# A change to a kernel

A Trainium2 kernel in raw Bass. Each change is traced through the code before it is run; then its result is given, and at the end why.

## The reference

~~~python
import numpy as np
import jax
import jax.numpy as jnp
def _softmax(x, axis=-1):
    return jax.nn.softmax(x, axis=axis)
def _gelu(x):
    return jax.nn.gelu(x, approximate=True)
def _silu(x):
    return jax.nn.silu(x)
def _sigmoid(x):
    return jax.nn.sigmoid(x)
def _layernorm(x, axis=-1, eps=1e-05):
    m = jnp.mean(x, axis=axis, keepdims=True)
    v = jnp.var(x, axis=axis, keepdims=True)
    return (x - m) / jnp.sqrt(v + eps)
def _scatter_add(tgt, idx, src, axis=0):
    return tgt.at[idx].add(src)
def _segment_sum(src, seg, n):
    return jax.ops.segment_sum(src, seg, n)
kernel_name = 'mk_adj_preln_d1_adj_r2_e39c36'
def setup_inputs(seed: int=0):
    np.random.seed(seed)
    _w = jnp.asarray
    def _rec_inputs():
        import jax
        import jax.numpy as jnp
        _gk = jax.random.key(seed)
        x = -0.0005207 + 1.001 * jax.random.normal(jax.random.fold_in(_gk, 1), (4096, 128), jnp.float32)
        _w = (1.0 + jnp.arange(4096, dtype=jnp.float32)) ** (-0.5)
        _w = _w / _w.mean()
        _pij = jnp.clip(0.00390625 * _w[:, None] * _w[None, :], 0.0, 1.0)
        _a = jax.random.uniform(jax.random.fold_in(_gk, 2), (4096, 4096)) < _pij
        adj = _a.astype(jnp.int32)
        return (x, adj)
    x, adj = _rec_inputs()
    def _L0_gnn_setup():
        import jax, jax.numpy as jnp
        import numpy as np
        ALPHA = 0.2
        NEG_INF = -9000000000000000.0
        key = jax.random.key(seed)
        k1, k2, k3, k4 = jax.random.split(key, 4)
        N, F_in, F_out = (4096, 128, 128)
        x = jax.random.normal(k1, (N, F_in), dtype=jnp.float32)
        adj = jax.random.randint(k2, (N, N), 0, 2, dtype=jnp.int32)
        W = jax.random.normal(k3, (F_in, F_out), dtype=jnp.float32) * (1.0 / np.sqrt(F_in))
        a = jax.random.normal(k4, (2 * F_out, 1), dtype=jnp.float32) * 0.05
        return {'x': x, 'adj': adj, 'W': W, 'a': a}
    _L0_gnn_all = _L0_gnn_setup()
    _L0_gnn_in = {k: v for k, v in _L0_gnn_all.items() if k in ('W', 'a')}
    del _L0_gnn_all
    return {'x': x, 'adj': adj, 'L0_gnn_W': _L0_gnn_in['W'], 'L0_gnn_a': _L0_gnn_in['a']}
def reference(x, adj, L0_gnn_W, L0_gnn_a):
    import jax
    import jax.numpy as jnp
    def _L0_gnn_ref(x, adj, W, a):
        import jax, jax.numpy as jnp
        import numpy as np
        ALPHA = 0.2
        NEG_INF = -9000000000000000.0
        h = x @ W
        F_out = h.shape[1]
        a1 = a[:F_out, 0]
        a2 = a[F_out:, 0]
        s1 = h @ a1
        s2 = h @ a2
        e = jax.nn.leaky_relu(s1[:, None] + s2[None, :], negative_slope=ALPHA)
        scores = jnp.where(adj > 0, e, NEG_INF)
        attention = jax.nn.softmax(scores, axis=1)
        h_prime = attention @ h
        return jax.nn.elu(h_prime)
    h = jnp.maximum(_layernorm(x, axis=-1), 0.0)
    x = x + _L0_gnn_ref(h, adj, L0_gnn_W, L0_gnn_a)
    return x
_drawn_inputs = setup_inputs
def setup_inputs(seed=0):
    import zlib
    import numpy as np
    out = dict(_drawn_inputs(seed))
    spreads = {}
    factors = {}
    for name, (base, spread) in spreads.items():
        noise = np.random.default_rng([zlib.crc32(name.encode()), seed]).standard_normal(out[name].shape)
        drawn = base * np.exp(spread * noise) if base else spread * noise
        out[name] = jnp.asarray(drawn.astype(out[name].dtype))
    for name, factor in factors.items():
        out[name] = (out[name] * factor).astype(out[name].dtype)
    return out
~~~

## The kernel

This version passes the check below. Lines that stand in the diff are not repeated here, as marked.

~~~python
import concourse.bass as bass
from concourse import mybir
from contextlib import ExitStack
def gat_kernel(nc: bass.Bass, x: bass.AP, adj: bass.AP, adjT: bass.AP, W: bass.AP, wT: bass.AP, a: bass.AP,
               out: bass.AP):
    import math
    fp32 = mybir.dt.float32
    fp16 = mybir.dt.float16
    bf16 = mybir.dt.bfloat16
    i32 = mybir.dt.int32
    ALU = mybir.AluOpType
    ACT = mybir.ActivationFunctionType
    AX = mybir.AxisListType
    P = 128
    N, F = x.shape
    T = N // P
    GT = 4
    G = T // GT
    GC = GT * P
    CT = 8
    C = T // CT
    ST = 8
    S = T // ST
    SC = ST * P
    HB = ST // 2
    PB = 2
    Q = T // PB
    PC = PB * SC
    R = 8
    MR = 4
    WR = 8
    D = F + 1
    EPS = 1e-5
    SLOPE = 0.2
    NEG = -9000000000000000.0
    LIFT = 2.0 ** 96
# ... lines 37 to 42 stand in the diff
    x_v = x.rearrange("(p t) f -> p t f", p=P)
    out_v = out.rearrange("(p t) f -> p t f", p=P)
    adj_v = adj.rearrange("(p t) n -> t p n", p=P)
    ctx = ExitStack()
    with ctx:
        def sb(name, shape, dt=fp32):
            return ctx.enter_context(nc.sbuf_tensor(name, shape, dt))
        def sem(name):
            return ctx.enter_context(nc.semaphore(name))
        xs = sb("xs", [P, T, F])
        ww = sb("ww", [P, F + 2])
        wT_sb = sb("wT_sb", [P, F])
        a_sb = sb("a_sb", [P, 2])
        ident = sb("ident", [P, P])
        ones = sb("ones", [P, P])
        bst = sb("bst", [P, T, 6])
# ... lines 59 to 64 stand in the diff
        rest = sb("rest", [P, D])
        hsum_part = sb("hsum_part", [P, 3, D], bf16)
        hsum_rows = sb("hsum_rows", [96, D], bf16)
# ... lines 68 to 77 stand in the diff
        flag = sb("flag", [P, 1], i32)
        cqf = sb("cqf", [P, 2, T])
        cqp = sb("cqp", [P, 2, T])
        vf = sb("vf", [P, T])
        cp = sb("cp", [P, N])
        gf = sb("gf", [P, 2, GT, D])
        gs = sb("gs", [P, T, 2 * D], fp16)
        ring = sb("ring", [P, R, PC], i32)
        mask = sb("mask", [P, MR, PC], bf16)
        w = sb("w", [P, WR, SC])
        XN = 4
        xn = w[:, 0:2, :].rearrange("p b (g k f) -> p (b g) k f", g=2, k=GT)
        yT = w[:, 2, :].rearrange("p (g n) -> p g n", g=2)
        acc = sb("acc", [P, ST, D])
        rt = sb("rt", [P, ST])
        res = sb("res", [P, ST, F])
        en = sb("en", [P, ST, F])
        late = w[:, 7, :]
        row_adj = ring[:, 0:2, :].rearrange("p k n -> p (k n)")
        scores = w[:, 0:4, :].rearrange("p b n -> p (b n)")
        penalty = ring[:, 2:4, :].rearrange("p k n -> p (k n)").bitcast(fp32)
        scores_t = scores.rearrange("p (q t) -> p t q", t=T)
        s2_bc = cp[:, :]
        s2_bc_t = cp[:, :].rearrange("p (q t) -> p t q", t=T)
        probs_T = late[:, 0:GC]
        g_hp = late[:, GC:GC + F]
        g_en = late[:, GC + F:GC + 2 * F]
        g_res = late[:, GC + 2 * F:GC + 3 * F]
        g_cols = late[:, GC + 3 * F:GC + 3 * F + 4]
        neg_max, den = g_cols[:, 0:1], g_cols[:, 1:2]
        ps = ctx.enter_context(nc.psum_tensor("ps", [P, 8, 512], fp32))
        cqp16 = cqp[:, :, :].bitcast(fp16).rearrange("p c (n h) -> p c n h", h=2)
        w16 = [w[:, k, :].bitcast(fp16).rearrange("p (n h) -> p n h", h=2) for k in range(WR)]
        x_in = [sem(f"x_in{c}") for c in range(C)]
# ... lines 112 to 117 stand in the diff
        ww_ready = sem("ww_ready")
        norm_ready = sem("norm_ready")
        dve_step = sem("dve_step")
        act_step = sem("act_step")
        pool_step = sem("pool_step")
        var_ready = sem("var_ready")
        std_ready = sem("std_ready")
        rstd_ready = sem("rstd_ready")
        xn_pool = sem("xn_pool")
        xn_dve = sem("xn_dve")
        xT_ready = sem("xT_ready")
        yT_ready = sem("yT_ready")
        h_mm = sem("h_mm")
        h_ready = sem("h_ready")
        ysum_ready = sem("ysum_ready")
        hsum_mm = sem("hsum_mm")
        hsum_ready = sem("hsum_ready")
# ... lines 135 to 143 stand in the diff
        cq_hi = sem("cq_hi")
        cq_ready = sem("cq_ready")
        c_turned = sem("c_turned")
        c_act = sem("c_act")
        c_dve = sem("c_dve")
        gf_ready = sem("gf_ready")
        g_hi = sem("g_hi")
        g_ready = sem("g_ready")
        mask_ready = sem("mask_ready")
        w_ready = sem("w_ready")
        w_used = sem("w_used")
        acc_done = sem("acc_done")
        hi_copied = sem("hi_copied")
        acc_ready = sem("acc_ready")
        fin_step = sem("fin_step")
        min_ready = sem("min_ready")
        en_ready = sem("en_ready")
        res_ready = sem("res_ready")
        gen_col = sem("gen_col")
        gen_row = sem("gen_row")
        gen_s2 = sem("gen_s2")
        gen_adj = sem("gen_adj")
        gen_step = sem("gen_step")
        gen_scores = sem("gen_scores")
        gen_probs = sem("gen_probs")
        gen_turned = sem("gen_turned")
        gen_copied = sem("gen_copied")
        gen_num = sem("gen_num")
        gen_min = sem("gen_min")
        gen_exp = sem("gen_exp")
        gen_res = sem("gen_res")
        gen_out = sem("gen_out")
        block = ctx.enter_context(nc.Block())
        def chosen(eng):
            eng.wait_ge(flag_ready, 1)
            return eng.value_load(flag[0:1, 0:1], min_val=0, max_val=1)
        @block.sync
        def _(sp):
            for c in range(C):
                sp.dma_start(xs[:, c * CT:(c + 1) * CT, :], x_v[:, c * CT:(c + 1) * CT, :]).then_inc(x_in[c], 16)
            for k in range(R):
                sp.dma_start(ring[:, k, :], adjT[k]).then_inc(adj_in[k], 16)
            general = chosen(sp)
            with sp.If(general == 0):
                with sp.Fori(1, S * Q // R) as r:
# ... lines 189 to 194 stand in the diff
                sp.dma_start(row_adj, adj_v[0]).then_inc(gen_adj, 16)
                with sp.Fori(1, T) as t:
                    sp.wait_ge(gen_scores, t)
                    sp.dma_start(row_adj, adj_v[t]).then_inc(gen_adj, 16)
        @block.gpsimd
        def _(pool):
            nc.gpsimd.memset(ident[:, :], 0.0).then_inc(ident_zero, 1)
            pool.wait_ge(ident_zero, 1)
            nc.gpsimd.affine_select(out=ident[:, :], in_=ident[:, :], compare_op=ALU.not_equal, fill=1.0,
                                    base=0, pattern=[[-1, P]], channel_multiplier=1).then_inc(ident_ready, 1)
            nc.gpsimd.memset(ones[:, :], 1.0)
# ... lines 206 to 218 stand in the diff
                    pool.wait_ge(g_ready, u - 1)
                for k in range(GT):
                    t = u * GT + k
                    last = nc.gpsimd.tensor_scalar(gf[:, u % 2, k, :], hs[:, t, 0:D], vf[:, t:t + 1], GSCALE,
                                                   ALU.mult, ALU.mult)
                last.then_inc(gf_ready, 1)
                pool.wait_ge(g_hi, u + 1)
# ... lines 226 to 232 stand in the diff
                for u in range(1, G):
                    g_unit(u)
                pool.wait_ge(hsum_ready, 1)
                steps = [0]
                def step(ins):
                    steps[0] += 1
                    ins.then_inc(pool_step, 1)
                    pool.wait_ge(pool_step, steps[0])
                step(nc.gpsimd.tensor_copy(hsum_part[:, 0, :], hsum[:, :]))
                step(nc.gpsimd.tensor_tensor(rest[:, :], hsum[:, :], hsum_part[:, 0, :], ALU.subtract))
                step(nc.gpsimd.tensor_copy(hsum_part[:, 1, :], rest[:, :]))
                step(nc.gpsimd.tensor_tensor(rest[:, :], rest[:, :], hsum_part[:, 1, :], ALU.subtract))
                step(nc.gpsimd.tensor_copy(hsum_part[:, 2, :], rest[:, :]))
# ... lines 246 to 255 stand in the diff
                    pool.dma_start(out_v[:, bass.ds(t, 1), :], g_res.unsqueeze(1)).then_inc(gen_out, 16)
                pool.wait_ge(gen_out, 16 * T)
        @block.tensor
        def _(pe):
            def turn(g):
                pe.wait_ge(xn_pool, g + 1)
                pe.wait_ge(xn_dve, g + 1)
                if g >= 2:
                    pe.wait_ge(yT_ready, g - 1)
# ... lines 265 to 273 stand in the diff
                if g + 1 < G:
                    turn(g + 1)
                pe.wait_ge(yT_ready, g + 1)
                if g >= 2:
                    pe.wait_ge(h_ready, g - 1)
                for k in range(GT):
                    last = nc.tensor.matmul(ps[:, 2 + 2 * (g % 2) + k // 2, (k % 2) * 256:(k % 2) * 256 + F + 2],
                                            yT[:, g % 2, k * P:(k + 1) * P], ww[:, :], start=True, stop=True)
# ... lines 282 to 294 stand in the diff
                    last = nc.tensor.transpose(ps[:, g, k * P:(k + 1) * P], cqp[:, 0, t:t + 1].to_broadcast([P, P]),
                                               ident[:, :])
                last.then_inc(c_turned, 1)
            pe.wait_ge(ysum_ready, 1)
# ... lines 299 to 306 stand in the diff
                        pe.wait_ge(g_ready, jb // GT + 1)
                    if first and jb == T - 1:
                        pe.wait_ge(hrows_ready, 1)
                    pe.wait_ge(w_ready, s * T + (jb + 1))
                    for i in range(ST):
                        if jb == 0 and not first and i % HB == 0:
                            pe.wait_ge(acc_ready, (s - 1) * 2 + (i // HB + 1))
                        hi = w16[jb % WR][:, i * P:(i + 1) * P, 1]
                        lo = w16[jb % WR][:, i * P:(i + 1) * P, 0]
                        nc.tensor.matmul(ps[:, i, 0:2 * D], hi, gs[:, jb, :], start=(jb == 0), stop=False)
                        if jb == T - 1:
                            nc.tensor.matmul(ps[:, i, 0:D], tiny[:, :], hsum_rows[:, :], start=False, stop=False)
                        last = nc.tensor.matmul(ps[:, i, 0:D], lo, gs[:, jb, 0:D], start=False,
                                                stop=(jb == T - 1))
                        if jb == T - 1 and i % HB == HB - 1:
                            last.then_inc(acc_done, 1)
                    if jb < T - 1:
                        last.then_inc(w_used, 1)
            general = chosen(pe)
            with pe.If(general == 0):
                super_tile(0, True)
                with pe.Fori(1, S) as s:
                    super_tile(s, False)
            with pe.If(general == 1):
                with pe.Fori(0, T) as t:
                    pe.wait_ge(gen_col, t + 1)
                    nc.tensor.matmul(ps[:, 0, 0:P], square[:, :], ident[:, :], start=True, stop=True).then_inc(gen_row, 1)
                with pe.Fori(0, T) as t:
                    pe.wait_ge(gen_probs, t + 1)
                    for g in range(G):
                        for k in range(GT):
                            last = nc.tensor.transpose(ps[:, 0, k * P:(k + 1) * P], scores_t[:, g * GT + k, :],
                                                       ident[:, :])
                        last.then_inc(gen_turned, 1)
                        pe.wait_ge(gen_copied, t * G + (g + 1))
                        for k in range(GT):
                            j = g * GT + k
                            last = nc.tensor.matmul(ps[:, 1, 0:F], probs_T[:, k * P:(k + 1) * P], hs[:, j, 0:F],
                                                    start=(j == 0), stop=(j == T - 1))
                    last.then_inc(gen_num, 1)
        @block.scalar
        def _(act):
            act.dma_start(wT_sb[:, :], wT).then_inc(w_in, 16)
            act.dma_start(ww[:, 0:F], W).then_inc(w_in, 16)
            act.dma_start(a_sb[:, :], a).then_inc(w_in, 16)
            def deviations(c):
                act.wait_ge(var_ready, c + 1)
                nc.scalar.activation(std[:, c * CT:(c + 1) * CT], mv[:, c * CT:(c + 1) * CT, 1], ACT.Sqrt,
                                     bias=EPS).then_inc(std_ready, 1)
            def read_h(g):
# ... lines 357 to 365 stand in the diff
                if g >= 2:
                    act.wait_ge(h_mm, g - 1)
                nc.scalar.activation(yT[:, g % 2, :], ps[:, g % 2, :], ACT.Relu,
                                     accum_out=ysum[:, g:g + 1]).then_inc(yT_ready, 1)
# ... lines 370 to 379 stand in the diff
                                 scale=SLOPE - 1.0).then_inc(act_step, 1)
            act.wait_ge(act_step, 1)
            nc.scalar.mul(cqp16[:, :, :, 1], cqf[:, :, :], TRUNC).then_inc(cq_hi, 1)
            nc.scalar.activation(vf[:, :], sc[:, :, 1], ACT.Exp, bias=neg_m2[:, :]).then_inc(v_ready, 1)
# ... lines 384 to 417 stand in the diff
                pieces(0, True)
                with act.Fori(1, S) as s:
                    pieces(s, False)
                copy_high(S - 1)
                exponential(S - 1)
            with act.If(general == 1):
                with act.Fori(0, T) as t:
                    act.wait_ge(gen_scores, t + 1)
                    nc.scalar.activation(scores, scores, ACT.Exp, bias=neg_max, accum_out=den).then_inc(gen_probs, 1)
                    for g in range(G):
                        act.wait_ge(gen_turned, t * G + (g + 1))
                        nc.scalar.copy(probs_T, ps[:, 0, :]).then_inc(gen_copied, 1)
                    act.wait_ge(gen_min, t + 1)
                    nc.scalar.activation(g_en, g_en, ACT.Exp).then_inc(gen_exp, 1)
        @block.vector
        def _(dve):
            steps = [0]
            def step(ins):
# ... lines 436 to 501 stand in the diff
                    dve.wait_ge(mask_ready, s * Q + (q + 1))
                if jb >= WR:
                    dve.wait_ge(w_used, s * (T - 1) + (jb - WR + 1))
                elif not first and jb < WR - 1:
                    dve.wait_ge(w_used, (s - 1) * (T - 1) + (T - WR + jb + 1))
                elif not first:
                    dve.wait_ge(acc_done, s * 2)
                nc.vector.scalar_tensor_tensor(
                    w[:, jb % WR, :], cp[:, bass.ds(s * SC, SC)], cqp[:, 1, jb:jb + 1],
                    mask[:, q % MR, (jb % PB) * SC:(jb % PB + 1) * SC], ALU.max, ALU.min).then_inc(w_ready, 1)
# ... lines 512 to 540 stand in the diff
            general = chosen(dve)
            with dve.If(general == 0):
                blocks(0, True)
# ... lines 544 to 549 stand in the diff
                    nc.vector.tensor_copy(square[:, :], sc[:, bass.ds(t, 1), 1].to_broadcast([P, P])).then_inc(gen_col, 1)
                    dve.wait_ge(gen_row, t + 1)
                    nc.vector.tensor_copy(s2_bc_t[:, bass.ds(t, 1), :],
                                          ps[:, 0, 0:P].unsqueeze(1)).then_inc(gen_s2, 1)
                    dve.wait_ge(gen_s2, t + 1)
                STEPS = 7
                def row_tile(t, first):
                    done = [0]
                    def gstep(ins):
                        done[0] += 1
                        ins.then_inc(gen_step, 1)
                        dve.wait_ge(gen_step, t * STEPS + done[0])
                    dve.wait_ge(gen_adj, 16 * (t + 1))
                    nc.vector.tensor_scalar(penalty, row_adj, 0.0, NEG, ALU.is_le, ALU.mult)
                    gstep(nc.vector.tensor_scalar(scores, s2_bc, sc[:, bass.ds(t, 1), 0], None, ALU.add))
                    gstep(nc.vector.scalar_tensor_tensor(scores, scores, SLOPE, scores, ALU.mult, ALU.max))
                    gstep(nc.vector.tensor_tensor(scores, scores, penalty, ALU.add))
                    gstep(nc.vector.reduce_max(g_cols[:, 2:3], scores, AX.X))
                    nc.vector.tensor_scalar(neg_max, g_cols[:, 2:3], -1.0, None, ALU.mult).then_inc(gen_scores, 1)
                    dve.wait_ge(gen_probs, t + 1)
                    gstep(nc.vector.reciprocal(g_cols[:, 3:4], den))
                    dve.wait_ge(gen_num, t + 1)
                    if not first:
                        dve.wait_ge(gen_out, 16 * t)
                    gstep(nc.vector.tensor_scalar(g_hp, ps[:, 1, 0:F], g_cols[:, 3:4], None, ALU.mult))
                    nc.vector.tensor_scalar(g_en, g_hp, 0.0, None, ALU.min).then_inc(gen_min, 1)
                    dve.wait_ge(gen_exp, t + 1)
                    gstep(nc.vector.scalar_tensor_tensor(g_hp, g_hp, 0.0, g_en, ALU.max, ALU.add))
                    nc.vector.scalar_tensor_tensor(g_res.unsqueeze(1), g_hp.unsqueeze(1), -1.0,
                                                   xs[:, bass.ds(t, 1), :], ALU.add, ALU.add).then_inc(gen_res, 1)
                row_tile(0, True)
                with dve.Fori(1, T) as t:
                    row_tile(t, False)
    return nc
def kernel(x, adj, L0_gnn_W, L0_gnn_a):
    import numpy as _np
    import concourse.bacc as _bacc
    from concourse import mybir as _mybir
    from concourse.bass_utils import run_bass_kernel_spmd as _run
    nc = _bacc.Bacc("TRN2", target_bir_lowering=False, num_devices=1)
    x, adj, W, a = (_np.asarray(v) for v in (x, adj, L0_gnn_W, L0_gnn_a))
    blocks = adj.reshape(128, 4, 8, 128, 16, 2).transpose(1, 4, 3, 5, 2, 0).reshape(64, 128, 2048)
    arrays = {
        "x": _np.ascontiguousarray(x),
        "adj": _np.ascontiguousarray(adj),
        "adjT": _np.ascontiguousarray(blocks),
        "W": _np.ascontiguousarray(W),
        "wT": _np.ascontiguousarray(W.T),
        "a": _np.ascontiguousarray(a.reshape(2, 128).T),
    }
    args = [nc.dram_tensor(f"in_{n}", v.shape, _mybir.dt.from_np(v.dtype), kind="ExternalInput").ap()
            for n, v in arrays.items()]
    args.append(nc.dram_tensor("out", x.shape, _mybir.dt.float32, kind="ExternalOutput").ap())
    gat_kernel(nc, *args)
    r = _run(nc, [{f"in_{n}": v for n, v in arrays.items()}], core_ids=[0])
    return r.results[0]["out"]
~~~

## The check

Each version is built for the chip and then run in the instruction-level simulator with its race detector on. The run must end, and the outputs must be finite and agree with the reference within bounds. A version can fail by a data race, a semaphore race, a deadlock, NaN or inf, wrong values, a read of memory that it has not written, or a refusal by the build. The simulator fills memory that was never written with NaN and refuses most reads of bytes that still belong to an earlier tile. The race detector takes semaphore waits and drains, with what follows from them, as order. Queue order serves between TensorE's matmuls and transposes, except in the row-tile case below; on another engine it does not order a compute instruction's write after an earlier compute instruction's read, whatever the distance. It also counts as data races, when nothing orders them, two engines on one PSUM bank and 32-partition quadrant, reads included; two matmuls from different row tiles of one tiling mode into one bank and quadrant; and two Pool instructions in which different Q7 cores both read or both write the same 16 partitions, the cores being counted from each operand's start partition. A wait on an engine's compute instruction covers its earlier compute instructions. Most reads of SBUF or PSUM bytes last written under another tensor's name are refused, padding included.

## Change 1, to the kernel above

~~~diff
--- before.py
+++ after.py
@@ -37,6 +37,7 @@
     LOGTOP = 12 * math.log(2.0)
     GSCALE = 1024.0
     TRUNC = 1.0 - 2.0 ** -11
+    WARM = 24
     TINY = 2.0 ** -80
     WINDOW = -100.0
     NORM2_MAX, NORM2_MIN = 30.0, 2.0 ** -8
@@ -59,6 +60,7 @@
         mv = sb("mv", [P, T, 2])
         std = sb("std", [P, T])
         rstd = sb("rstd", [P, T])
+        shift = sb("shift", [P, T])
         ysum = sb("ysum", [P, G + 1])
         square = sb("square", [P, P])
         hsum = sb("hsum", [P, D])
@@ -68,10 +70,9 @@
         tiny = sb("tiny", [96, P], bf16)
         hs = sb("hs", [P, T, F + 2])
         sc = sb("sc", [P, T, 2])
-        st = sb("st", [P, 4])
-        m5 = sb("m5", [P, 1])
-        diag = sb("diag", [4, 4])
-        mx = sb("mx", [P, 4])
+        st = sb("st", [P, 3])
+        m5 = sb("m5", [P, 3])
+        mx = sb("mx", [P, 3])
         bias_cq = sb("bias_cq", [P, 1])
         neg_m2 = sb("neg_m2", [P, 1])
         viol = sb("viol", [P, 4])
@@ -112,6 +113,7 @@
         w_in = sem("w_in")
         adj_in = [sem(f"adj_in{k}") for k in range(R)]
         out_done = sem("out_done")
+        last_out = sem("last_out")
         ident_zero = sem("ident_zero")
         ident_ready = sem("ident_ready")
         wa_mm = sem("wa_mm")
@@ -135,9 +137,12 @@
         hrows_ready = sem("hrows_ready")
         st_ready = sem("st_ready")
         st_t = sem("st_t")
-        diag_ready = sem("diag_ready")
+        max_ready = sem("max_ready")
         mx_mm = sem("mx_mm")
         bias_ready = sem("bias_ready")
+        bn_step = sem("bn_step")
+        mx_read = sem("mx_read")
+        ones_col = sem("ones_col")
         flag_ready = sem("flag_ready")
         ones_ready = sem("ones_ready")
         v_ready = sem("v_ready")
@@ -189,9 +194,15 @@
                     for k in range(R):
                         sp.wait_ge(mask_ready, r * R + (k - R + 1))
                         sp.dma_start(ring[:, k, :], adjT[r * R + k]).then_inc(adj_in[k], 16)
+                for half in range(2):
+                    sp.wait_ge(res_ready, (S - 1) * 2 + half + 1)
+                    t = (S - 1) * ST + half * HB
+                    sp.dma_start(out_v[:, t:t + HB, :], res[:, half * HB:(half + 1) * HB, :]).then_inc(last_out, 16)
+                sp.wait_ge(last_out, 32)
             with sp.If(general == 1):
                 for k in range(R):
                     sp.wait_ge(adj_in[k], 16)
+                sp.wait_ge(mask_ready, 2)
                 sp.dma_start(row_adj, adj_v[0]).then_inc(gen_adj, 16)
                 with sp.Fori(1, T) as t:
                     sp.wait_ge(gen_scores, t)
@@ -206,13 +217,13 @@
             nc.gpsimd.memset(tiny[:, :], TINY / 32)
             nc.gpsimd.memset(hsum[:, F:D], float(N)).then_inc(ones_ready, 1)
             for g in range(G):
-                pool.wait_ge(rstd_ready, g // 2 + 1)
+                pool.wait_ge(rstd_ready, 2 * (g // 2 + 1))
                 if g >= XN:
                     pool.wait_ge(xT_ready, g - XN + 1)
                 for k in range(GT - 1):
                     t = g * GT + k
-                    last = nc.gpsimd.tensor_scalar(xn[:, g % XN, k, :], xs[:, t, :], mv[:, t, 0:1],
-                                                   rstd[:, t:t + 1], ALU.subtract, ALU.mult)
+                    last = nc.gpsimd.tensor_scalar(xn[:, g % XN, k, :], xs[:, t, :], rstd[:, t:t + 1],
+                                                   shift[:, t:t + 1], ALU.mult, ALU.add)
                 last.then_inc(xn_pool, 1)
             def g_unit(u):
                 if u >= 2:
@@ -226,7 +237,7 @@
                 nc.gpsimd.tensor_tensor(gs[:, u * GT:(u + 1) * GT, D:2 * D], gf[:, u % 2, :, :],
                                         gs[:, u * GT:(u + 1) * GT, 0:D], ALU.subtract).then_inc(g_ready, 1)
             pool.wait_ge(v_ready, 1)
-            pool.wait_ge(cq_ready, 1)
+            pool.wait_ge(ones_col, 1)
             g_unit(0)
             general = chosen(pool)
             with pool.If(general == 0):
@@ -246,10 +257,10 @@
                 for k in range(3):
                     last = nc.gpsimd.tensor_copy(hsum_rows[32 * k:32 * k + 32, :], hsum_part[32 * k:32 * k + 32, k, :])
                 last.then_inc(hrows_ready, 1)
-                with pool.Fori(0, S) as s:
-                    pool.wait_ge(res_ready, s + 1)
+                with pool.Fori(0, S - 1) as s:
+                    pool.wait_ge(res_ready, s * 2 + 2)
                     pool.dma_start(out_v[:, bass.ds(s * ST, ST), :], res[:, :, :]).then_inc(out_done, 16)
-                pool.wait_ge(out_done, 16 * S)
+                pool.wait_ge(out_done, 16 * (S - 1))
             with pool.If(general == 1):
                 with pool.Fori(0, T) as t:
                     pool.wait_ge(gen_res, t + 1)
@@ -265,9 +276,11 @@
                 for k in range(GT):
                     last = nc.tensor.transpose(ps[:, g % 2, k * P:(k + 1) * P], xn[:, g % XN, k, :], ident[:, :])
                 last.then_inc(xT_ready, 1)
+            pe.wait_ge(ident_ready, 1)
+            for k in range(WARM):
+                nc.tensor.transpose(ps[:, 7, 0:P], ident[:, :], ident[:, :])
             pe.wait_ge(w_in, 48)
             nc.tensor.matmul(ps[:, 7, 0:2], wT_sb[:, :], a_sb[:, :], start=True, stop=True).then_inc(wa_mm, 1)
-            pe.wait_ge(ident_ready, 1)
             turn(0)
             pe.wait_ge(ww_ready, 1)
             for g in range(G):
@@ -282,13 +295,13 @@
                 last.then_inc(h_mm, 1)
             pe.wait_ge(st_ready, 1)
             pe.wait_ge(norm_ready, 1)
-            nc.tensor.transpose(ps[0:4, 0, 0:P], st[:, :], ident[:, :]).then_inc(st_t, 1)
-            pe.wait_ge(diag_ready, 1)
-            pe.wait_ge(ones_ready, 1)
-            nc.tensor.matmul(ps[:, 6, 0:4], ones[0:4, :], diag[:, :], start=True, stop=True).then_inc(mx_mm, 1)
+            nc.tensor.transpose(ps[0:3, 6, 0:P], st[:, :], ident[:, :]).then_inc(st_t, 1)
+            pe.wait_ge(max_ready, 1)
+            nc.tensor.matmul(ps[:, 7, 0:3], m5[0:3, 0:1].to_broadcast([3, P]), ident[0:3, 0:3], start=True,
+                             stop=True).then_inc(mx_mm, 1)
             pe.wait_ge(cq_ready, 1)
             pe.wait_ge(h_ready, G)
-            pe.wait_ge(bias_ready, 1)
+            pe.wait_ge(mx_read, 1)
             for g in range(G):
                 for k in range(GT):
                     t = g * GT + k
@@ -299,8 +312,8 @@
             pe.wait_ge(c_dve, 1)
             nc.tensor.matmul(ps[:, 0, 0:F], square[:, :], ww[:, 0:F], start=True, stop=True).then_inc(hsum_mm, 1)
             pe.wait_ge(hsum_ready, 1)
-            pe.wait_ge(c_dve, 2)
-            pe.wait_ge(c_act, 6)
+            pe.wait_ge(c_dve, 4)
+            pe.wait_ge(c_act, 4)
             def super_tile(s, first):
                 for jb in range(T):
                     if first and jb % GT == 0:
@@ -357,9 +370,15 @@
                 act.wait_ge(h_mm, g + 1)
                 v = ps[:, 2 + 2 * (g % 2):4 + 2 * (g % 2), :].rearrange("p b (k c) -> p (b k) c", k=2)
                 nc.scalar.copy(hs[:, g * GT:(g + 1) * GT, :], v[:, :, 0:F + 2]).then_inc(h_ready, 1)
+            def sanitise(s, q, first):
+                act.wait_ge(adj_in[q % R], 16 * (s * (Q // R) + (q // R + 1)))
+                if not (first and q < MR):
+                    act.wait_ge(w_ready, (s * Q + (q - MR + 1)) * PB)
+                nc.scalar.activation(mask[:, q % MR, :], ring[:, q % R, :], ACT.Relu,
+                                     scale=LIFT).then_inc(mask_ready, 1)
             deviations(0)
             act.wait_ge(w_in, 48)
-            nc.scalar.activation(square[:, :], wT_sb[:, :], ACT.Square, accum_out=st[:, 3:4]).then_inc(norm_ready, 1)
+            nc.scalar.activation(square[:, :], wT_sb[:, :], ACT.Square, accum_out=st[:, 2:3]).then_inc(norm_ready, 1)
             deviations(1)
             for g in range(G):
                 act.wait_ge(xT_ready, g + 1)
@@ -370,10 +389,11 @@
                 if g % 2 == 0 and g // 2 + 2 < C:
                     deviations(g // 2 + 2)
                 if g == 4:
-                    nc.scalar.activation(m5[0:1, :], std[0:1, 0:1], ACT.Exp, scale=0.0)
+                    nc.scalar.activation(rt[0:1, 0:1], std[0:1, 0:1], ACT.Exp, scale=0.0)
                 if g >= 1:
                     read_h(g - 1)
             read_h(G - 1)
+            sanitise(0, 0, True)
             act.wait_ge(bias_ready, 1)
             nc.scalar.activation(cqf[:, 0, :], sc[:, :, 0], ACT.Exp, bias=bias_cq[:, :], scale=1.0 - SLOPE)
             nc.scalar.activation(cqf[:, 1, :], sc[:, :, 1], ACT.Exp, bias=bias_cq[:, :],
@@ -384,34 +404,32 @@
             def g_high(u):
                 act.wait_ge(gf_ready, u + 1)
                 nc.scalar.copy(gs[:, u * GT:(u + 1) * GT, 0:D], gf[:, u % 2, :, :]).then_inc(g_hi, 1)
-            def sanitise(s, q, first):
-                act.wait_ge(adj_in[q % R], 16 * (s * (Q // R) + (q // R + 1)))
-                if not (first and q < MR):
-                    act.wait_ge(w_ready, (s * Q + (q - MR + 1)) * PB)
-                nc.scalar.activation(mask[:, q % MR, :], ring[:, q % R, :], ACT.Relu,
-                                     scale=LIFT).then_inc(mask_ready, 1)
-            for g in range(1, G):
+            for g in range(1, G, 2):
                 act.wait_ge(c_turned, g + 1)
-                if g < 7:
-                    nc.scalar.copy(cp[:, g * GC:(g + 1) * GC], ps[:, g, :]).then_inc(c_act, 1)
+                nc.scalar.copy(cp[:, g * GC:(g + 1) * GC], ps[:, g, :]).then_inc(c_act, 1)
                 if g == 1:
                     g_high(0)
+                if g == 5:
+                    sanitise(0, 1, True)
             def copy_high(s):
                 for half in range(2):
                     act.wait_ge(acc_done, s * 2 + (half + 1))
                     b = half * HB
                     nc.scalar.copy(acc[:, b:b + HB, :], ps[:, b:b + HB, 0:D]).then_inc(hi_copied, 1)
             def exponential(s):
-                act.wait_ge(min_ready, s + 1)
-                nc.scalar.activation(en[:, :, :], en[:, :, :], ACT.Exp).then_inc(en_ready, 1)
+                for half in range(2):
+                    b = half * HB
+                    act.wait_ge(min_ready, s * 2 + (half + 1))
+                    nc.scalar.activation(en[:, b:b + HB, :], en[:, b:b + HB, :], ACT.Exp).then_inc(en_ready, 1)
             def pieces(s, first):
                 for q in range(Q):
                     if first and q % 2 == 1 and q // 2 + 1 < G:
                         g_high(q // 2 + 1)
-                    sanitise(s, q, first)
+                    if not first or q >= 2:
+                        sanitise(s, q, first)
                     if q == 1 and not first:
                         copy_high(s - 1)
-                    if q == 4 and not first:
+                    if q == 3 and not first:
                         exponential(s - 1)
             general = chosen(act)
             with act.If(general == 0):
@@ -436,66 +454,72 @@
                 steps[0] += 1
                 ins.then_inc(dve_step, 1)
                 dve.wait_ge(dve_step, steps[0])
-            def stats(c):
+            def moments(c):
                 dve.wait_ge(x_in[c], 16)
                 for t in range(c * CT, (c + 1) * CT):
-                    last = nc.vector.bn_stats(bst[:, t, :], xs[:, t, :])
-                step(last)
+                    nc.vector.bn_stats(bst[:, t, :], xs[:, t, :]).then_inc(bn_step, 1)
+            def aggregate(c):
+                dve.wait_ge(bn_step, (c + 1) * CT)
                 for t in range(c * CT, (c + 1) * CT):
                     last = nc.vector.bn_aggr(mv[:, t, :], bst[:, t, :])
                 last.then_inc(var_ready, 1)
             def normalise(c):
+                cols = slice(c * CT, (c + 1) * CT)
                 dve.wait_ge(std_ready, c + 1)
-                nc.vector.reciprocal(rstd[:, c * CT:(c + 1) * CT], std[:, c * CT:(c + 1) * CT]).then_inc(rstd_ready, 1)
-                dve.wait_ge(rstd_ready, c + 1)
+                nc.vector.reciprocal(rstd[:, cols], std[:, cols]).then_inc(rstd_ready, 1)
+                dve.wait_ge(rstd_ready, 2 * c + 1)
+                nc.vector.scalar_tensor_tensor(shift[:, cols], mv[:, cols, 0], -1.0, rstd[:, cols], ALU.mult,
+                                               ALU.mult).then_inc(rstd_ready, 1)
                 for g in (2 * c, 2 * c + 1):
                     if g >= XN:
                         dve.wait_ge(xT_ready, g - XN + 1)
                     t = g * GT + GT - 1
                     nc.vector.tensor_scalar(xn[:, g % XN, GT - 1, :], xs[:, t, :], mv[:, t, 0:1],
                                             rstd[:, t:t + 1], ALU.subtract, ALU.mult).then_inc(xn_dve, 1)
-            stats(0)
-            stats(1)
-            normalise(0)
-            dve.wait_ge(wa_mm, 1)
-            nc.vector.tensor_copy(ww[:, F:F + 2], ps[:, 7, 0:2]).then_inc(ww_ready, 1)
-            stats(2)
-            normalise(1)
-            stats(3)
-            normalise(2)
-            normalise(3)
+            moments(0)
+            aggregate(0)
+            for c in range(1, C):
+                moments(c)
+                if c == 2:
+                    dve.wait_ge(wa_mm, 1)
+                    nc.vector.tensor_copy(ww[:, F:F + 2], ps[:, 7, 0:2]).then_inc(ww_ready, 1)
+                normalise(c - 1)
+                aggregate(c)
+            normalise(C - 1)
             dve.wait_ge(h_ready, G)
-            nc.vector.tensor_copy(sc[:, :, :], hs[:, :, F:F + 2])
-            nc.vector.reduce_max(st[:, 0:2], hs[:, :, F:F + 2].rearrange("p t c -> p c t"), AX.X)
-            step(nc.vector.tensor_reduce(m5[:, :], hs[:, :, F + 1], AX.X, ALU.min))
-            nc.vector.tensor_scalar(st[:, 2:3], m5[:, :], -1.0, None, ALU.mult).then_inc(st_ready, 1)
-            nc.vector.memset(hs[:, :, F:D], 1.0)
+            nc.vector.tensor_reduce(m5[:, 1:2], hs[:, :, F + 1], AX.X, ALU.min)
+            nc.vector.reduce_max(m5[:, 2:3], hs[:, :, F], AX.X)
+            step(nc.vector.reduce_max(st[:, 1:2], hs[:, :, F + 1], AX.X))
+            nc.vector.scalar_tensor_tensor(st[:, 0:1], m5[:, 1:2], -1.0, m5[:, 2:3], ALU.mult,
+                                           ALU.max).then_inc(st_ready, 1)
+            nc.vector.tensor_copy(sc[:, :, :], hs[:, :, F:F + 2]).then_inc(dve_step, 1)
+            steps[0] += 1
             dve.wait_ge(st_t, 1)
-            step(nc.vector.reduce_max(m5[0:4, :], ps[0:4, 0, 0:P], AX.X))
-            nc.vector.tensor_scalar(diag[:, :], ident[0:4, 0:4], m5[0:4, :], None, ALU.mult).then_inc(diag_ready, 1)
+            nc.vector.reduce_max(m5[0:3, 0:1], ps[0:3, 6, 0:P], AX.X).then_inc(max_ready, 1)
             dve.wait_ge(mx_mm, 1)
-            step(nc.vector.tensor_copy(mx[:, :], ps[:, 6, 0:4]))
-            step(nc.vector.tensor_tensor(viol[:, 0:1], mx[:, 0:1], mx[:, 2:3], ALU.max))
-            nc.vector.tensor_scalar(bias_cq[:, :], viol[:, 0:1], SLOPE - 1.0, LOGTOP, ALU.mult, ALU.add)
-            nc.vector.tensor_scalar(neg_m2[:, :], mx[:, 1:2], -1.0, None, ALU.mult).then_inc(bias_ready, 1)
-            step(nc.vector.tensor_tensor(viol[:, 1:2], viol[:, 0:1], mx[:, 1:2], ALU.add))
-            nc.vector.tensor_scalar(viol[:, 1:2], viol[:, 1:2], 1.0 - SLOPE, -WINDOW, ALU.mult, ALU.add)
-            nc.vector.tensor_scalar(viol[:, 2:3], mx[:, 3:4], -NORM2_MAX, None, ALU.add)
-            step(nc.vector.tensor_scalar(viol[:, 3:4], mx[:, 3:4], -1.0, NORM2_MIN, ALU.mult, ALU.add))
+            nc.vector.tensor_scalar(bias_cq[:, :], ps[:, 7, 0:1], SLOPE - 1.0, LOGTOP, ALU.mult, ALU.add)
+            nc.vector.tensor_scalar(neg_m2[:, :], ps[:, 7, 1:2], -1.0, None, ALU.mult).then_inc(bias_ready, 1)
+            nc.vector.tensor_copy(mx[:, :], ps[:, 7, 0:3]).then_inc(mx_read, 1)
             dve.wait_ge(cq_hi, 1)
             nc.vector.tensor_tensor(cqp16[:, :, :, 0], cqf[:, :, :], cqp16[:, :, :, 1], ALU.subtract).then_inc(cq_ready, 1)
-            step(nc.vector.reduce_max(m5[:, :], viol[:, 1:4], AX.X))
-            nc.vector.tensor_scalar(flag[:, :], m5[:, :], 0.0, None, ALU.is_gt).then_inc(flag_ready, 1)
+            dve.wait_ge(mx_read, 1)
+            step(nc.vector.tensor_tensor(viol[:, 0:1], mx[:, 0:1], mx[:, 1:2], ALU.add))
+            nc.vector.tensor_scalar(viol[:, 1:2], viol[:, 0:1], 1.0 - SLOPE, -WINDOW, ALU.mult, ALU.add)
+            nc.vector.tensor_scalar(viol[:, 2:3], mx[:, 2:3], -NORM2_MAX, None, ALU.add)
+            step(nc.vector.tensor_scalar(viol[:, 3:4], mx[:, 2:3], -1.0, NORM2_MIN, ALU.mult, ALU.add))
+            step(nc.vector.reduce_max(viol[:, 0:1], viol[:, 1:4], AX.X))
+            nc.vector.tensor_scalar(flag[:, :], viol[:, 0:1], 0.0, None, ALU.is_gt).then_inc(flag_ready, 1)
+            nc.vector.memset(hs[:, :, F:D], 1.0).then_inc(ones_col, 1)
             step(nc.vector.reduce_sum(ysum[:, G:G + 1], ysum[:, 0:G], AX.X))
             nc.vector.tensor_copy(square[:, :], ysum[:, G:G + 1].to_broadcast([P, P])).then_inc(ysum_ready, 1)
-            dve.wait_ge(c_turned, 1)
-            nc.vector.tensor_copy(cp[:, 0:GC], ps[:, 0, :]).then_inc(c_dve, 1)
+            for g in range(0, G, 2):
+                dve.wait_ge(c_turned, g + 1)
+                nc.vector.tensor_copy(cp[:, g * GC:(g + 1) * GC], ps[:, g, :]).then_inc(c_dve, 1)
             dve.wait_ge(hsum_mm, 1)
             dve.wait_ge(ones_ready, 1)
             nc.vector.tensor_copy(hsum[:, 0:F], ps[:, 0, 0:F]).then_inc(hsum_ready, 1)
-            dve.wait_ge(c_turned, G)
-            nc.vector.tensor_copy(cp[:, (G - 1) * GC:G * GC], ps[:, G - 1, :]).then_inc(c_dve, 1)
             dve.wait_ge(c_act, 1)
+            dve.wait_ge(c_dve, 4)
             def weights(s, jb, first):
                 q = jb // PB
                 if jb % PB == 0:
@@ -512,29 +536,36 @@
             def add_low(s):
                 for half in range(2):
                     dve.wait_ge(hi_copied, s * 2 + (half + 1))
-                    b = half * HB
-                    nc.vector.tensor_tensor(acc[:, b:b + HB, :], acc[:, b:b + HB, :], ps[:, b:b + HB, D:2 * D],
-                                            ALU.add).then_inc(acc_ready, 1)
-                dve.wait_ge(acc_ready, s * 2 + 2)
-                nc.vector.reciprocal(rt[:, :], acc[:, :, F]).then_inc(fin_step, 1)
-                dve.wait_ge(fin_step, s * 3 + 1)
-                nc.vector.tensor_tensor(acc[:, :, 0:F], acc[:, :, 0:F], rt[:, :].unsqueeze(2).to_broadcast([P, ST, F]),
-                                        ALU.mult).then_inc(fin_step, 1)
-                dve.wait_ge(fin_step, s * 3 + 2)
-                nc.vector.tensor_scalar(en[:, :, :], acc[:, :, 0:F], 0.0, None, ALU.min).then_inc(min_ready, 1)
+                    b = slice(half * HB, (half + 1) * HB)
+                    nc.vector.tensor_tensor(acc[:, b, :], acc[:, b, :], ps[:, b, D:2 * D], ALU.add).then_inc(acc_ready, 1)
+            def scale(s):
+                for half in range(2):
+                    b = slice(half * HB, (half + 1) * HB)
+                    dve.wait_ge(acc_ready, s * 2 + (half + 1))
+                    nc.vector.reciprocal(rt[:, b], acc[:, b, F]).then_inc(fin_step, 1)
+                    dve.wait_ge(fin_step, s * 6 + (2 * half + 1))
+                    nc.vector.tensor_tensor(acc[:, b, 0:F], acc[:, b, 0:F],
+                                            rt[:, b].unsqueeze(2).to_broadcast([P, HB, F]), ALU.mult).then_inc(fin_step, 1)
+                    dve.wait_ge(fin_step, s * 6 + (2 * half + 2))
+                    nc.vector.tensor_scalar(en[:, b, :], acc[:, b, 0:F], 0.0, None, ALU.min).then_inc(min_ready, 1)
             def finish(s):
-                dve.wait_ge(en_ready, s + 1)
-                nc.vector.scalar_tensor_tensor(acc[:, :, 0:F], acc[:, :, 0:F], 0.0, en[:, :, :], ALU.max,
-                                               ALU.add).then_inc(fin_step, 1)
-                dve.wait_ge(fin_step, s * 3 + 3)
-                nc.vector.scalar_tensor_tensor(res[:, :, :], acc[:, :, 0:F], -1.0, xs[:, bass.ds(s * ST, ST), :],
-                                               ALU.add, ALU.add).then_inc(res_ready, 1)
+                for half in range(2):
+                    b = slice(half * HB, (half + 1) * HB)
+                    dve.wait_ge(en_ready, s * 2 + (half + 1))
+                    nc.vector.scalar_tensor_tensor(acc[:, b, 0:F], acc[:, b, 0:F], 0.0, en[:, b, :], ALU.max,
+                                                   ALU.add).then_inc(fin_step, 1)
+                    dve.wait_ge(fin_step, s * 6 + (5 + half))
+                    nc.vector.scalar_tensor_tensor(res[:, b, :], acc[:, b, 0:F], -1.0,
+                                                   xs[:, bass.ds(s * ST + half * HB, HB), :],
+                                                   ALU.add, ALU.add).then_inc(res_ready, 1)
             def blocks(s, first):
                 for jb in range(T):
                     weights(s, jb, first)
-                    if not first and jb == 2:
+                    if not first and jb == 1:
                         add_low(s - 1)
-                    if not first and jb == 12:
+                    if not first and jb == 4:
+                        scale(s - 1)
+                    if not first and jb == 14:
                         finish(s - 1)
                 if not first:
                     dve.wait_ge(out_done, 16 * s)
@@ -544,6 +575,7 @@
                 with dve.Fori(1, S) as s:
                     blocks(s, False)
                 add_low(S - 1)
+                scale(S - 1)
                 finish(S - 1)
             with dve.If(general == 1):
                 with dve.Fori(0, T) as t:
~~~

### Trace

1. Hunks in order.
   - Constants and tiles: `WARM = 24`, `shift` [P,32], `st`/`mx` 4 to 3 columns, `m5` 1 to 3, `diag` dropped.
   - Semaphores: `last_out`, `max_ready` (for `diag_ready`), `bn_step`, `mx_read`, `ones_col`.
   - sync: stores the last super tile in two halves; general path adds `mask_ready` 2.
   - gpsimd: xn = x*rstd+shift; `rstd_ready` counts two per chunk; `ones_col` replaces `cq_ready`; output loop is S-1 trips.
   - tensor: 24 warm transposes in bank 7; `st` turned into bank 6; maxima broadcast into bank 7; `c_dve` 4, `c_act` 4.
   - scalar: `sanitise(0,0)` and `(0,1)` early; odd g copied to `cp`; dummy Exp into `rt`; exponential in halves at q 3.
   - vector: `moments`/`aggregate`, shift, new maxima chain, even g copies, `scale` split out, `finish` in halves, at jb 1, 4, 14.

2. Does the layernorm front end deadlock? C=4, CT=8. Vector order: moments 0, aggregate 0 (`bn_step` 8), moments 1, normalise 0, aggregate 1 (16), moments 2, ww copy, normalise 1, aggregate 2 (24), moments 3, normalise 2, aggregate 3 (32), normalise 3. Scalar runs deviations 0, 1, then 2 at g=0 and 3 at g=2. Deviations 2 needs `var_ready` 3, after normalise 1, whose groups 2 and 3 are below XN=4. Deviations 3 needs `var_ready` 4, after normalise 2, which waits `xT_ready` 1 and 2. `turn(1)` stands in the tensor g=0 trip and needs only normalise 0 and `ww_ready`, the latter set before normalise 1. No cycle.

3. `rstd_ready`: chunk c adds reciprocal (2c+1) and shift (2c+2). Vector waits 2c+1; Pool waits `2 * (g // 2 + 1)`, so g=0,1 wait 2 and g=6,7 wait 8. One engine makes all increments, in order. The value x*rstd + (-mean*rstd) is algebraically the old one. `mv` is settled by `var_ready` then `std_ready`.

4. Bank 7: 24 transposes and the `wa_mm` matmul are TensorE writes, in issue order. Vector reads after `wa_mm`, then sets `ww_ready`, which tensor waits before anything else there. The transposes need `ident`; `pe.wait_ge(ident_ready, 1)` now stands ahead of them.

5. Maxima. `m5[:,1:2]` is the minimum of s2 and `m5[:,2:3]` the maximum of s1. The `step` on `st[:, 1:2]` covers both, then `st[:,0:1]` = max(-min s2, max s1), which is the old `viol[:,0:1]`. `st[:,2:3]` comes from scalar under `norm_ready`. The transpose gives rows 0..2 in bank 6; reduce_max fills `m5[0:3,0:1]`. The matmul has K=3, a step-0 stationary [3,128] and moving `ident[0:3,0:3]`: column j equals m5[j] on all partitions. A step-0 fp32 operand already feeds the `cqp` transposes.

6. Does the three-row matmul clash with full-array ones in bank 7? The earlier ones are closed by `ww_ready`. The later turn of g=7 waits `mx_read`, and that copy comes after the bias reads on Vector. Bank 6 is protected by `max_ready` before g=6. Banks 0 to 5 had scalar readers, covered by `pe.wait_ge(h_ready, G)`.

7. `sc` copy: it increments `dve_step` and `steps` becomes 2 without a wait. Scalar reads `sc` only after `bias_ready`, set by a later Vector instruction. The `viol[:, 0:1]` step waits 3, so the memset of `hs[:, :, F:D]` follows the finished reads of those columns. Pool reads `hs[...,0:D]` after `ones_col`, the replacement for the lost meaning of `cq_ready`.

8. `viol[:,0:1]` is rewritten by the final reduce_max after a step that covers its reader; inputs 1:4 do not overlap it. `flag` follows another step. `mx` is read after `mx_read`.

9. `cp`: scalar copies g=1,3,5,7 (4 increments), Vector g=0,2,4,6 (4). The hsum matmul overwrites bank 0 after `c_dve` 1, i.e. the g=0 copy. Vector's s=0 weights read g=0,1: `c_act` 1 and `c_dve` 4. Is s=1 ordered after scalar's g=3 copy? At jb=8 Vector waits `w_used`, which tensor raises only after `c_act` 4. In the general path `gen_row` comes after the same tensor wait.

10. Early sanitise: q=0 and 1 need `adj_in[0]`, `adj_in[1]`, loaded before `chosen(sp)`. `pieces(0)` resumes at q=2, so `mask_ready` still equals q+1. In the general path `row_adj` overlays ring slots 0 and 1; `sp.wait_ge(mask_ready, 2)` orders their overwrite. Scalar's `g_high(0)` needs `gf_ready` 1, whose Pool work needs only `v_ready` and `ones_col`. Both are reached.

11. Middle trip s=1. Vector jb=0,1 uses mask q=0, then `add_low(0)` waits `hi_copied` 1,2. Scalar does q=0, q=1, then copies after `acc_done` 1,2. `sanitise(1,1)` waits `w_ready` 28, already met. Tensor's jb=0 waits `acc_ready` 1 and 2, which come from `add_low`. Scalar's q=3 waits `w_ready` 32, met, then blocks on `min_ready` 1; Vector reaches `scale(0)` at jb=4 with mask q=2 already made. `finish(0)` at jb=14 waits `en_ready` 1,2. No cycle.

12. `fin_step`: scale raises it to 6s+1..6s+4, finish to 6s+5 and 6s+6; waits use `2 * half + 1`, `2 * half + 2`, `5 + half`. For s=3: 19 to 24. Matching. Old reads of `rt` and `en` are covered by these waits. The min's read of `acc` before finish writes it is closed through `min_ready` and `en_ready`.

13. Is `acc` safe from `copy_high(s)` while finish(s-1)'s last add reads it? `acc_done` needs the jb=31 `w_ready`, which comes after jb=14 on Vector, so that read is covered. PSUM: scalar reads banks 4..7 while Vector reads 0..3, split by `hi_copied`; tensor re-enters each half after `acc_ready`.

14. Stores: Pool trips s=0,1,2 wait `res_ready` 2,4,6, `out_done` ends at 48. blocks(s) ends on `out_done` 16s; blocks(3) needs 48, reachable since finish(2) ran at jb=14. Then finish(3) writes `res`; sync waits 7 and 8 and stores rows t=24..27 and 28..31, ending at `last_out` 32. Disjoint from Pool's rows.

15. Dummy Exp writes `rt[0:1,0:1]`; Vector's reciprocal comes far later, behind `h_ready`. Space grows by about 112 bytes per partition; the printed tiles total about 204,400 of about 212,800 bytes. The lines of `g_unit` and the turns that the listing leaves out stand in the diff; nothing printed depends on a changed count there.

16. Weighing: no fault found. The riskiest new access is the reuse of bank 7 for the maxima and then the g=7 turn, closed by `pe.wait_ge(mx_read, 1)`; next is the split fin/res counting, which balances. The forecast is a pass.

Verdict before the run: it passes the check (chance of passing: 88 in 100).

### Result

The version passed the check.

## Why change 1 passed

A near version failed with a data race:

~~~text
RaceCondition: Single-core race (core 0)
READ(ring) without proper synchronization with prior op WRITE(ring) that updates gen_adj to 16, but this READ only waited on gen_adj >= 0. The prior op is SDMA packets on HWDGE queue of SP (qSPDynamicHW) engines 0,1,2,3,4,5,6,7,8,9,10,11,12,13,14,15 (#12 on engine 0).
Prior Instruction I-178 :  SP DMACopy wait:S[adj_in7]>=16 out=[dt.int32@ring_set:[[16384, 128], [1, 4096]]] in=[dt.int32@in_adj_set:[[131072, 128], [1, 4096]]] queue=qSPDynamicHW mode=Copy oob_is_err=True cce_op=AluOpType.bypass single_packet=False ant_dge_precooked=True  update:S[gen_adj]+=16
[cut]
~~~

From that version to this one:

~~~diff
--- before.py
+++ after.py
@@ -203,4 +203,5 @@
                 for k in range(R):
                     sp.wait_ge(adj_in[k], 16)
+                sp.wait_ge(mask_ready, 2)
                 sp.dma_start(row_adj, adj_v[0]).then_inc(gen_adj, 16)
                 with sp.Fori(1, T) as t:
~~~

The place where the change could most easily break is the shared memory `row_adj = ring[:, 0:2, :]`. The two calls `sanitise(0, 0, True)` and `sanitise(0, 1, True)` now run on ScalarE before `general = chosen(act)`. They therefore read ring slots 0 and 1 on the general path too, where `sp.dma_start(row_adj, adj_v[0])` overwrites those slots. The loop over `adj_in[k]` orders that DMA after the earlier loads, but not after ScalarE's reads.

The added line `sp.wait_ge(mask_ready, 2)` closes this. Each early call ends in `.then_inc(mask_ready, 1)`, and no other `mask_ready` increment precedes the branch, so 2 means that both reads are complete.

The near version differs only by lacking that line. Its message names I-178, an SP DMA that waits `adj_in7` >= 16, writes `ring` and updates `gen_adj`, against a READ of `ring` that waited on nothing for it. The reader is cut off in the message and is likely one of the early sanitise activations. The rule comes from the check: a DMA's write and a compute instruction's read of the same bytes need an order from semaphore waits or drains, or what follows from them. Before the change, the printed sanitise calls stood only in the `general == 0` branch, so no such read existed. In the near version only `mask` takes the raced bytes, and no printed general-path line reads `mask`. Its behaviour on a chip was not run.

The trace in hindsight. Step 10 decided it: it saw that `row_adj` overlays ring slots 0 and 1 and closed the overwrite with `sp.wait_ge(mask_ready, 2)`. The near version's race confirms that this line is needed. Step 16 ranked the bank 7 reuse as the riskiest access instead, which no run shown tests by itself. The recounts hold: `w_ready` 28 and 32, `fin_step` 19 to 24 for s=3, `res_ready` 7 and 8, `out_done` 48, and about 204,400 bytes of printed tiles. Step 10's claim about `g_high(0)` and step 15's remark can be read off the lines of `g_unit` in the listing and the diff; the pass supports both for the simulator only.

To carry over. When a read is moved ahead of a runtime branch, look in both branches for writes to aliases of its buffer, and check that each first write waits for the completion of that read as well as for the load that filled the buffer.
